# A change to a kernel

A Trainium2 kernel in raw Bass. Each change is traced through the code before it is run; then its result is given, and at the end why.

## The inputs

From the reference program:

~~~python
kernel_name = 'mk_adaln_ffn_d2_seqx_r8_b0f2a8'
~~~

The reference program's inputs, by name, type and shape:

~~~text
x: float32 [128, 32, 512]
itok_B_0_15: int32 [128]
itok_B_0_30: int32 [128]
L0_cond_weights: float32 [16, 32, 32]
L0_ffn_W_base: float32 [512, 512]
L0_ffn_b_base: float32 [512]
L0_ffn_enc0: float32 [32, 512]
L0_ffn_enc1: float32 [8, 512]
L0_ffn_coefs0: float32 [3, 512, 32]
L0_ffn_coefs1: float32 [3, 512, 8]
L0_ffn_mask0: bool [3, 512, 32]
L0_ffn_mask1: bool [3, 512, 8]
L1_cond_weights: float32 [32, 32, 32]
L1_ffn_kernel: bool [512, 512]
L1_ffn_scale: float32 []
~~~

## The kernel

This version passes the check below.

~~~python
from contextlib import ExitStack
import numpy as np
import concourse.bass as bass
from concourse import mybir
from concourse.bass import IndirectOffsetOnAxis
P = 128
SAMPLES, C, T = 128, 32, 512
PER_TILE = P // C
TILES = SAMPLES // PER_TILE
CHUNKS = T // P
KINDS0, KINDS1 = 16, 32
EXPERTS, R0, R1 = 3, 32, 8
R = R0 + R1
HALF = T // 2
QUARTER = T // 4 + 1
ENC_LOW = P // 2
SCALING = 16.0 / 32.0
LAYERS = 2
RING = 4
PAIR = 2
TURNS = TILES // RING
SIDES = ((0, 2), (3, 1))
COEFS = EXPERTS * 2 * R
PACKED = COEFS + COEFS // 4
def fourier_basis():
    t = np.arange(QUARTER, dtype=np.float64)
    f = np.empty((T, QUARTER), np.float64)
    f[0] = 1.0 / np.sqrt(T)
    for k in range(1, (T - 1) // 2 + 1):
        angle = 2.0 * np.pi * ((k * t) % T) / T
        f[2 * k - 1] = np.sqrt(2.0 / T) * np.cos(angle)
        f[2 * k] = np.sqrt(2.0 / T) * np.sin(angle)
    f[T - 1] = np.where(t % 2 == 0, 1.0, -1.0) / np.sqrt(T)
    by_row = f.reshape(P, CHUNKS, QUARTER).astype(np.float32)
    return np.ascontiguousarray(np.stack([by_row[:, list(side)] for side in SIDES]))
def build(nc, x, x_t, sines_in, cosines_in, mix0, w_base, b_base, enc,
          mix1, sign_bits, scale, basis, out):
    f32, f32r, u8 = mybir.dt.float32, mybir.dt.float32r, mybir.dt.uint8
    i32, u32 = mybir.dt.int32, mybir.dt.uint32
    ALU, ACT = mybir.AluOpType, mybir.ActivationFunctionType
    bf16 = mybir.dt.bfloat16
    x_tiles = x.rearrange("(n s) c t -> n (s c) t", s=PER_TILE)
    xt_tiles = x_t
    out_tiles = out.rearrange("(n s) c t -> n (s c) t", s=PER_TILE)
    mix_rows = [mix.rearrange("k c d -> (k c) d") for mix in (mix0, mix1)]
    ctx = ExitStack()
    with ctx:
        def sb(name, shape, dt):
            return ctx.enter_context(nc.sbuf_tensor(name, shape, dt))
        def bank(name):
            return ctx.enter_context(nc.psum_tensor(name, [P, T], f32))
        def sem(name):
            return ctx.enter_context(nc.semaphore(name))
        packed = [sb("packed_sines", [P, PACKED], i32), sb("packed_cosines", [P, PACKED + TILES * LAYERS], i32)]
        coefs = [rows[:, 0:COEFS].bitcast(f32).rearrange("p (e q r) -> p e q r", e=EXPERTS, q=2) for rows in packed]
        masks = [rows[:, COEFS:PACKED].bitcast(u8).rearrange("p (e q r) -> p e q r", e=EXPERTS, q=2) for rows in packed]
        kinds = packed[1][:, PACKED:].rearrange("p (t l) -> p t l", l=LAYERS)
        channel = sb("channel", [P, 1], i32)
        partition = sb("partition", [P, 1], i32)
        row_of = sb("row_of", [P, TILES, LAYERS], i32)
        row_now = sb("row_now", [P, RING, LAYERS], i32)
        gathered = sb("gathered", [P, RING, LAYERS, C], f32)
        mix0_parts = sb("mix0_parts", [P, RING, 2, C], f32r)
        blocks0 = sb("blocks0", [P, RING, 2, P], f32r)
        blocks1 = sb("blocks1", [P, RING, P], f32)
        idle = sb("idle", [P, T], bf16)
        w_sb = sb("w_sb", [P, CHUNKS, T], f32)
        basis_sb = sb("basis_sb", [P, 2, 2, QUARTER], f32)
        masked = sb("masked", [P, 2, EXPERTS, 2, R], f32)
        pair = sb("pair", [P, 2, 2, R], f32)
        decode = sb("decode", [P, 2, 3, 2, ENC_LOW], f32)
        enc_sb = sb("enc_sb", [ENC_LOW, T], f32)
        enc_parts = sb("enc_parts", [P, T], f32r)
        constant2 = sb("constant2", [P, 1], f32)
        sines = sb("sines", [P, 2, QUARTER], f32)
        spectrum = sb("spectrum", [P, T], f32)
        spectrum_high = sb("spectrum_high", [P, T], f32r)
        spectrum_low = sb("spectrum_low", [P, T], f32r)
        bits_sb = sb("bits_sb", [P, CHUNKS, T], u8)
        a_high = sb("a_high", [P, CHUNKS, T], f32r)
        a_low = sb("a_low", [P, CHUNKS, T], f32r)
        b_sign = sb("b_sign", [P, CHUNKS, T], f32r)
        ident = sb("ident", [P, P], f32)
        bias = sb("bias", [P, T], f32)
        scale_sb = sb("scale_sb", [P, 1], f32)
        warm = sb("warm", [P, 1], f32)
        x_in = sb("x_in", [P, RING, T], f32)
        xt_in = sb("xt_in", [P, RING, T], f32)
        x1 = sb("x1", [P, RING, T], f32)
        xt_high = sb("xt_high", [P, PAIR, T], f32r)
        xt_low = sb("xt_low", [P, PAIR, T], f32r)
        z_high = sb("z_high", [P, PAIR, T], f32r)
        z_low = sb("z_low", [P, PAIR, T], f32r)
        y_high = sb("y_high", [P, PAIR, T], f32r)
        y_low = sb("y_low", [P, PAIR, T], f32r)
        z_ps = [bank(f"z_ps{k}") for k in range(PAIR)]
        f0_ps, f1_ps = bank("f0_ps"), bank("f1_ps")
        a_ps = [bank(f"a_ps{k}") for k in range(CHUNKS)]
        y_ps = a_ps[2:4]
        halves = [slice(half * T // 2, (half + 1) * T // 2) for half in range(2)]
        end_ps = [a_ps[half][:, 0:T // 2] for half in range(2)]
        spectrum_parts = [slice(0, QUARTER), slice(HALF + QUARTER, T), slice(QUARTER, HALF + QUARTER)]
        sine_ps = [sums[:, 0:QUARTER] for sums in (z_ps)]
        cosine_ps = [sums[:, 0:QUARTER] for sums in (f1_ps, f0_ps)]
        partition_ready, channel_ready, row_of_ready = (
            sem("partition_ready"), sem("channel_ready"), sem("row_of_ready"))
        blocks_zero, idle_zero = sem("blocks_zero"), sem("idle_zero")
        w_loaded = [sem(f"w_loaded{c}") for c in range(CHUNKS)]
        packed_loaded = [sem(f"packed_loaded{side}") for side in range(2)]
        basis_loaded = [sem(f"basis_loaded{side}") for side in range(2)]
        enc_loaded, bits_loaded, bias_loaded, scale_loaded = (
            sem("enc_loaded"), sem("bits_loaded"), sem("bias_loaded"), sem("scale_loaded"))
        ident_zero, ident_ready = sem("ident_zero"), sem("ident_ready")
        masked_ready, pair_ready, decode_ready = sem("masked_ready"), sem("pair_ready"), sem("decode_ready")
        enc_zero, decode_zero = sem("enc_zero"), sem("decode_zero")
        negated, sines_done, cosines_done, sines_ready = (
            sem("negated"), sem("sines_done"), sem("cosines_done"), sem("sines_ready"))
        constant_ready, quarters_ready = sem("constant_ready"), sem("quarters_ready")
        enc_high_ready, enc_low_ready = sem("enc_high_ready"), sem("enc_low_ready")
        spectrum_high_ready, spectrum_low_ready = sem("spectrum_high_ready"), sem("spectrum_low_ready")
        a_done, a_high_ready, a_low_ready, b_ready = sem("a_done"), sem("a_high_ready"), sem("a_low_ready"), sem("b_ready")
        x_loaded = [sem(f"x_loaded{s}") for s in range(RING)]
        xt_loaded = [sem(f"xt_loaded{s}") for s in range(RING)]
        stored = [sem(f"stored{s}") for s in range(RING)]
        rows_gathered = [sem(f"rows_gathered{s}") for s in range(RING)]
        rows_named, mix_high_ready, mix_low_ready, expanded = (
            sem("rows_named"), sem("mix_high_ready"), sem("mix_low_ready"), sem("expanded"))
        ended, biased = sem("ended"), sem("biased")
        xt_high_ready, xt_low_ready, fed0 = sem("xt_high_ready"), sem("xt_low_ready"), sem("fed0")
        z_high_ready, z_low_ready, mixed0, x1_ready = (
            sem("z_high_ready"), sem("z_low_ready"), sem("mixed0"), sem("x1_ready"))
        mixed1, y_high_ready, y_low_ready, fed1, out_ready = (
            sem("mixed1"), sem("y_high_ready"), sem("y_low_ready"), sem("fed1"), sem("out_ready"))
        block = ctx.enter_context(nc.Block())
        def load_w(queue, c):
            queue.dma_start(w_sb[:, c, :], w_base[c * P:(c + 1) * P, :]).then_inc(w_loaded[c], 16)
        @block.sync
        def _(sp):
            for rows, rows_in, loaded in zip(packed, (sines_in, cosines_in), packed_loaded):
                sp.dma_start(rows[:, :], rows_in).then_inc(loaded, 16)
            load_w(sp, 0)
            load_w(sp, 1)
            sp.dma_start(bias[:, :], b_base.partition_broadcast(P)).then_inc(bias_loaded, 16)
            sp.dma_start(x_in[:, 0, :], x_tiles[0]).then_inc(x_loaded[0], 16)
            sp.dma_start(xt_in[:, 1, :], xt_tiles[1]).then_inc(xt_loaded[1], 16)
            sp.dma_start(xt_in[:, 2, :], xt_tiles[2]).then_inc(xt_loaded[2], 16)
            sp.dma_start(bits_sb[:, :, :], sign_bits.rearrange("(c p) f -> p c f", p=P)).then_inc(bits_loaded, 16)
            sp.dma_start(scale_sb[:, :], scale.partition_broadcast(P)).then_inc(scale_loaded, 16)
            sp.dma_start(x_in[:, 1, :], x_tiles[1]).then_inc(x_loaded[1], 16)
            sp.dma_start(xt_in[:, 3, :], xt_tiles[3]).then_inc(xt_loaded[3], 16)
            for slot in range(2, RING):
                sp.dma_start(x_in[:, slot, :], x_tiles[slot]).then_inc(x_loaded[slot], 16)
            def load(tile, slot):
                sp.wait_ge(xt_low_ready, tile - RING + 1)
                sp.dma_start(xt_in[:, slot, :], xt_tiles[bass.ds(tile, 1)].rearrange("a p t -> (a p) t")
                             ).then_inc(xt_loaded[slot], 16)
                sp.wait_ge(biased, tile - RING + 1)
                sp.dma_start(x_in[:, slot, :], x_tiles[bass.ds(tile, 1)].rearrange("a p t -> (a p) t")
                             ).then_inc(x_loaded[slot], 16)
            def store(tile, slot):
                sp.wait_ge(out_ready, tile + 1)
                sp.dma_start(out_tiles[bass.ds(tile, 1)].rearrange("a p t -> (a p) t"), x1[:, slot, :]
                             ).then_inc(stored[slot], 16)
            with sp.Fori(0, TURNS - 1) as turn:
                for u in range(RING):
                    load(turn * RING + u + RING, u)
                    store(turn * RING + u, u)
            for tile in range(TILES - RING, TILES - 1):
                store(tile, tile % RING)
            for half, columns in enumerate(halves):
                sp.wait_ge(out_ready, TILES + half)
                sp.dma_start(out_tiles[TILES - 1][:, columns], x1[:, (TILES - 1) % RING, columns]).then_inc(ended, 16)
            for slot in range(RING):
                sp.wait_ge(stored[slot], 16 * len(range(slot, TILES - 1, RING)))
            sp.wait_ge(ended, 32)
        @block.gpsimd
        def _(pool):
            nc.gpsimd.memset(enc_sb[0:ENC_LOW, :], 0.0).then_inc(enc_zero, 1)
            nc.gpsimd.iota(partition[:, :], pattern=[[0, 1]], base=0, channel_multiplier=1).then_inc(partition_ready, 1)
            nc.gpsimd.memset(ident[:, :], 0.0).then_inc(ident_zero, 1)
            pool.wait_ge(ident_zero, 1)
            nc.gpsimd.affine_select(out=ident[:, :], in_=ident[:, :], compare_op=ALU.not_equal, fill=1.0, base=0,
                                    pattern=[[-1, P]], channel_multiplier=1).then_inc(ident_ready, 1)
            nc.gpsimd.memset(blocks0[:, :, :, :].bitcast(f32), 0.0).then_inc(blocks_zero, 1)
            def gather(rows, slot):
                for layer in range(LAYERS):
                    nc.gpsimd.indirect_dma_start(gathered[:, slot, layer, :], None, mix_rows[layer],
                                                 IndirectOffsetOnAxis(rows[:, layer:layer + 1].bitcast(u32), 0)
                                                 ).then_inc(rows_gathered[slot], 16)
            def add_bias(slot, turn):
                pool.wait_ge(x_loaded[slot], 16 * turn + 16)
                nc.gpsimd.tensor_tensor(out=x1[:, slot, :], in0=x_in[:, slot, :], in1=bias[:, :],
                                        op=ALU.add).then_inc(biased, 1)
            def name_rows(tile, slot):
                nc.gpsimd.tensor_copy(row_now[:, slot, :], row_of[:, bass.ds(tile, 1), :].rearrange("p a l -> p (a l)")
                                      ).then_inc(rows_named, 1)
            def prepare(tile, slot, turn, recycled=True, more=True, bias_too=True):
                if more:
                    pool.wait_ge(expanded, 2 * PER_TILE * (tile + 1))
                    name_rows(tile + RING, slot)
                    pool.wait_ge(rows_named, tile + 1)
                if recycled:
                    pool.wait_ge(stored[slot], 16 * turn)
                if not more:
                    pool.wait_ge(xt_low_ready, min(tile + 2, TILES))
                if bias_too:
                    add_bias(slot, turn)
                if more:
                    gather(row_now[:, slot, :], slot)
            pool.wait_ge(channel_ready, 1)
            pool.wait_ge(packed_loaded[1], 16)
            nc.gpsimd.tensor_scalar(row_of[:, :, :], kinds, float(C), channel[:, :], ALU.mult, ALU.add).then_inc(row_of_ready, 1)
            pool.wait_ge(row_of_ready, 1)
            gather(row_of[:, 0, :], 0)
            gather(row_of[:, 1, :], 1)
            pool.wait_ge(bias_loaded, 16)
            pool.wait_ge(a_low_ready, 1)
            add_bias(0, 0)
            gather(row_of[:, 2, :], 2)
            gather(row_of[:, 3, :], 3)
            pool.wait_ge(xt_low_ready, 3)
            add_bias(1, 0)
            for slot in range(RING):
                prepare(slot, slot, 0, recycled=False, bias_too=(slot >= 2))
            with pool.Fori(1, TURNS - 1) as turn:
                for slot in range(RING):
                    prepare(turn * RING + slot, slot, turn)
            for tile in range((TURNS - 1) * RING, TILES):
                prepare(tile, tile % RING, tile // RING, more=(tile + RING < TILES))
        @block.scalar
        def _(act):
            for side in range(2):
                act.dma_start(basis_sb[:, side, :, :], basis[side]).then_inc(basis_loaded[side], 16)
            act.wait_ge(enc_zero, 1)
            act.dma_start(enc_sb[0:R, :], enc).then_inc(enc_loaded, 16)
            act.wait_ge(idle_zero, 1)
            nc.scalar.activation(warm[:, :], idle[:, 0:1], ACT.Copy)
            load_w(act, 2)
            load_w(act, 3)
            act.dma_start(xt_in[:, 0, :], xt_tiles[0]).then_inc(xt_loaded[0], 16)
            def split_mix(slot, turn):
                act.wait_ge(rows_gathered[slot], 16 * LAYERS * (turn + 1))
                nc.scalar.activation(mix0_parts[:, slot, 0, :], gathered[:, slot, 0, :], ACT.Copy).then_inc(mix_high_ready, 1)
            def expand1(slot, tile, recycled=True):
                if recycled:
                    act.wait_ge(mixed1, tile - RING + 1)
                for j in range(PER_TILE):
                    part = slice(j * C, (j + 1) * C)
                    nc.scalar.activation(blocks1[part, slot, part], gathered[part, slot, 1, :], ACT.Copy).then_inc(expanded, 1)
            def expand0(slot, tile):
                act.wait_ge(mix_low_ready, tile + 1)
                for j in range(PER_TILE):
                    part = slice(j * C, (j + 1) * C)
                    nc.scalar.activation(blocks0[part, slot, :, part], mix0_parts[part, slot, :, :].bitcast(f32),
                                         ACT.Copy).then_inc(expanded, 1)
            def high_xt(tile, slot, turn, recycled=True):
                act.wait_ge(xt_loaded[slot], 16 * turn + 16)
                if recycled:
                    act.wait_ge(fed0, tile - 1)
                nc.scalar.activation(xt_high[:, slot % PAIR, :], xt_in[:, slot, :], ACT.Copy).then_inc(xt_high_ready, 1)
            def high_z(tile, slot, recycled=True):
                act.wait_ge(fed0, tile + 1)
                if recycled:
                    act.wait_ge(mixed0, tile - 1)
                nc.scalar.activation(z_high[:, slot % PAIR, :], z_ps[slot % PAIR][:, :], ACT.Copy).then_inc(z_high_ready, 1)
            def high_y(tile, slot, recycled=True):
                act.wait_ge(mixed1, tile + 1)
                if recycled:
                    act.wait_ge(fed1, tile - 1)
                nc.scalar.activation(y_high[:, slot % PAIR, :], y_ps[slot % PAIR][:, :], ACT.Copy).then_inc(y_high_ready, 1)
            def negate(side):
                act.wait_ge(decode_ready, 2 * side + 2)
                nc.scalar.activation(decode[:, side, 2, :, 0:R], decode[:, side, 1, :, 0:R], ACT.Copy, scale=-1.0).then_inc(negated, 1)
            def spectrum_part(n, quarters):
                act.wait_ge(quarters_ready, quarters)
                nc.scalar.activation(spectrum_high[:, spectrum_parts[n]], spectrum[:, spectrum_parts[n]], ACT.Copy, scale=SCALING
                                     ).then_inc(spectrum_high_ready, 1)
            negate(0)
            act.wait_ge(enc_loaded, 16)
            nc.scalar.activation(enc_parts[0:ENC_LOW, :], enc_sb[:, :], ACT.Copy).then_inc(enc_high_ready, 1)
            for n in range(2):
                act.wait_ge(sines_done, n + 1)
                nc.scalar.activation(sines[:, n, :], sine_ps[n], ACT.Copy).then_inc(sines_ready, 1)
            negate(1)
            spectrum_part(0, 1)
            spectrum_part(1, 2)
            spectrum_part(2, 4)
            high_xt(0, 0, 0, recycled=False)
            for k in range(CHUNKS):
                act.wait_ge(a_done, k + 1)
                nc.scalar.activation(a_high[:, k, :], a_ps[k][:, :], ACT.Copy).then_inc(a_high_ready, 1)
            high_xt(1, 1, 0, recycled=False)
            split_mix(0, 0)
            act.wait_ge(blocks_zero, 2)
            high_z(0, 0, recycled=False)
            expand0(0, 0)
            high_xt(2, 2, 0)
            expand1(0, 0, recycled=False)
            split_mix(1, 0)
            high_z(1, 1, recycled=False)
            expand1(1, 1, recycled=False)
            expand0(1, 1)
            def step(tile, u, turn, early=False, last=False, new=True):
                high_y(tile, u, recycled=not early or u >= PAIR)
                if new:
                    split_mix((u + 2) % RING, turn + (u + 2) // RING)
                if last:
                    split_mix((u + 3) % RING, turn + (u + 3) // RING)
                if new:
                    high_xt(tile + 3, (u + 3) % RING, turn + (u + 3) // RING)
                high_z(tile + 2, (u + 2) % RING)
                if new:
                    expand1((u + 2) % RING, tile + 2, recycled=not early or u >= 2)
                    expand0((u + 2) % RING, tile + 2)
                if last:
                    expand1((u + 3) % RING, tile + 3)
                    expand0((u + 3) % RING, tile + 3)
            for u in range(RING):
                step(u, u, 0, early=True)
            with act.Fori(1, TURNS - 1) as turn:
                for u in range(RING):
                    step(turn * RING + u, u, turn)
            step(TILES - 4, 0, TURNS - 1, last=True)
            step(TILES - 3, 1, TURNS - 1, new=False)
            high_y(TILES - 2, 2)
            high_y(TILES - 1, 3)
        @block.vector
        def _(dve):
            nc.vector.memset(idle[:, :], 0.0).then_inc(idle_zero, 1)
            nc.vector.memset(decode[:, :, :, :, :], 0.0).then_inc(decode_zero, 1)
            nc.vector.memset(blocks1[:, :, :], 0.0).then_inc(blocks_zero, 1)
            dve.wait_ge(partition_ready, 1)
            nc.vector.tensor_scalar(channel[:, :], partition[:, :], C - 1, None, ALU.bitwise_and).then_inc(channel_ready, 1)
            for side in range(2):
                dve.wait_ge(packed_loaded[side], 16)
                nc.vector.tensor_tensor(out=masked[:, side, :, :, :], in0=coefs[side], in1=masks[side], op=ALU.mult).then_inc(masked_ready, 1)
                dve.wait_ge(masked_ready, side + 1)
                nc.vector.tensor_tensor(out=pair[:, side, :, :], in0=masked[:, side, 0, :, :], in1=masked[:, side, 1, :, :], op=ALU.add).then_inc(pair_ready, 1)
                dve.wait_ge(pair_ready, side + 1)
                if side == 0:
                    dve.wait_ge(decode_zero, 1)
                for copy in range(2):
                    nc.vector.tensor_tensor(out=decode[:, side, 0:2, copy, 0:R], in0=pair[:, side, :, :], in1=masked[:, side, 2, :, :],
                                            op=ALU.add).then_inc(decode_ready, 1)
            def low_xt(tile, slot, recycled=True):
                dve.wait_ge(xt_high_ready, tile + 1)
                if recycled:
                    dve.wait_ge(fed0, tile - 1)
                nc.vector.tensor_tensor(out=xt_low[:, slot % PAIR, :], in0=xt_in[:, slot, :],
                                        in1=xt_high[:, slot % PAIR, :].bitcast(f32), op=ALU.subtract).then_inc(xt_low_ready, 1)
            def low_mix(tile, slot):
                dve.wait_ge(mix_high_ready, tile + 1)
                nc.vector.tensor_tensor(out=mix0_parts[:, slot, 1, :], in0=gathered[:, slot, 0, :],
                                        in1=mix0_parts[:, slot, 0, :].bitcast(f32), op=ALU.subtract).then_inc(mix_low_ready, 1)
            dve.wait_ge(enc_high_ready, 1)
            nc.vector.tensor_tensor(out=enc_parts[ENC_LOW:, :], in0=enc_sb[:, :], in1=enc_parts[0:ENC_LOW, :].bitcast(f32),
                                    op=ALU.subtract).then_inc(enc_low_ready, 1)
            dve.wait_ge(sines_ready, 1)
            nc.vector.tensor_scalar(constant2[:, :], sines[:, 0, 0:1], 2.0, None, ALU.mult).then_inc(constant_ready, 1)
            dve.wait_ge(constant_ready, 1)
            dve.wait_ge(cosines_done, 1)
            nc.vector.tensor_tensor(out=spectrum[:, 0:QUARTER], in0=cosine_ps[0], in1=sines[:, 0, :], op=ALU.add).then_inc(quarters_ready, 1)
            nc.vector.scalar_tensor_tensor(out=spectrum[:, T - 1:HALF + QUARTER - 1:-1], in0=cosine_ps[0][:, 1:QUARTER - 1], scalar=constant2[:, :],
                                           in1=sines[:, 0, 1:QUARTER - 1], op0=ALU.add, op1=ALU.subtract).then_inc(quarters_ready, 1)
            dve.wait_ge(cosines_done, 2)
            dve.wait_ge(sines_ready, 2)
            nc.vector.scalar_tensor_tensor(out=spectrum[:, HALF:QUARTER - 1:-1], in0=cosine_ps[1][:, 0:QUARTER - 1], scalar=constant2[:, :],
                                           in1=sines[:, 1, 0:QUARTER - 1], op0=ALU.add, op1=ALU.subtract).then_inc(quarters_ready, 1)
            nc.vector.tensor_tensor(out=spectrum[:, HALF + 1:HALF + QUARTER], in0=cosine_ps[1][:, 1:QUARTER], in1=sines[:, 1, 1:QUARTER],
                                    op=ALU.add).then_inc(quarters_ready, 1)
            for n, columns in enumerate(spectrum_parts):
                dve.wait_ge(spectrum_high_ready, n + 1)
                nc.vector.scalar_tensor_tensor(out=spectrum_low[:, columns], in0=spectrum[:, columns], scalar=SCALING,
                                               in1=spectrum_high[:, columns].bitcast(f32), op0=ALU.mult, op1=ALU.subtract
                                               ).then_inc(spectrum_low_ready, 1)
            def low_z(tile, slot, recycled=True):
                dve.wait_ge(z_high_ready, tile + 1)
                if recycled:
                    dve.wait_ge(mixed0, tile - 1)
                nc.vector.tensor_tensor(out=z_low[:, slot % PAIR, :], in0=z_ps[slot % PAIR][:, :],
                                        in1=z_high[:, slot % PAIR, :].bitcast(f32), op=ALU.subtract).then_inc(z_low_ready, 1)
            def low_y(tile, slot, recycled=True):
                dve.wait_ge(y_high_ready, tile + 1)
                if recycled:
                    dve.wait_ge(fed1, tile - 1)
                nc.vector.tensor_tensor(out=y_low[:, slot % PAIR, :], in0=y_ps[slot % PAIR][:, :],
                                        in1=y_high[:, slot % PAIR, :].bitcast(f32), op=ALU.subtract).then_inc(y_low_ready, 1)
            def residual0(tile, slot):
                dve.wait_ge(biased, tile + 1)
                dve.wait_ge(mixed0, tile + 1)
                nc.vector.tensor_tensor(out=x1[:, slot, :], in0=f0_ps[:, :], in1=x1[:, slot, :],
                                        op=ALU.add).then_inc(x1_ready, 1)
            def residual1(tile, slot):
                dve.wait_ge(fed1, tile + 1)
                nc.vector.scalar_tensor_tensor(out=x1[:, slot, :], in0=f1_ps[:, :], scalar=scale_sb[:, 0:1],
                                               in1=x1[:, slot, :], op0=ALU.mult, op1=ALU.add).then_inc(out_ready, 1)
            low_xt(0, 0, recycled=False)
            for k in range(CHUNKS):
                dve.wait_ge(a_high_ready, k + 1)
                nc.vector.tensor_tensor(out=a_low[:, k, :], in0=a_ps[k][:, :], in1=a_high[:, k, :].bitcast(f32),
                                        op=ALU.subtract).then_inc(a_low_ready, 1)
            low_mix(0, 0)
            low_xt(1, 1, recycled=False)
            low_z(0, 0, recycled=False)
            low_xt(2, 2)
            residual0(0, 0)
            low_mix(1, 1)
            low_z(1, 1, recycled=False)
            dve.wait_ge(bits_loaded, 16)
            nc.vector.tensor_scalar(b_sign[:, :, :], bits_sb[:, :, :], 2.0, -1.0, ALU.mult, ALU.add).then_inc(b_ready, 1)
            dve.wait_ge(scale_loaded, 16)
            def step(tile, u, early=False, last=False):
                low_y(tile, u, recycled=not early or u >= PAIR)
                low_mix(tile + 2, (u + 2) % RING)
                if last:
                    low_mix(tile + 3, (u + 3) % RING)
                low_xt(tile + 3, (u + 3) % RING)
                low_z(tile + 2, (u + 2) % RING)
                residual1(tile, u)
                residual0(tile + 1, (u + 1) % RING)
            for u in range(RING):
                step(u, u, early=True)
            with dve.Fori(1, TURNS - 1) as turn:
                for u in range(RING):
                    step(turn * RING + u, u)
            step(TILES - 4, 0, last=True)
            low_y(TILES - 3, 1)
            residual0(TILES - 2, 2)
            low_z(TILES - 1, 3)
            residual1(TILES - 3, 1)
            residual0(TILES - 1, 3)
            low_y(TILES - 2, 2)
            low_y(TILES - 1, 3)
            residual1(TILES - 2, 2)
            for half, columns in enumerate(halves):
                dve.wait_ge(fed1, TILES + half)
                nc.vector.scalar_tensor_tensor(out=x1[:, (TILES - 1) % RING, columns], in0=end_ps[half], scalar=scale_sb[:, 0:1],
                                               in1=x1[:, (TILES - 1) % RING, columns], op0=ALU.mult, op1=ALU.add).then_inc(out_ready, 1)
        @block.tensor
        def _(pe):
            pe.wait_ge(idle_zero, 1)
            def warm_up(count, to=f0_ps):
                for _ in range(count):
                    nc.tensor.matmul(to[:, :], idle[:, 0:P], idle[:, :], start=True, stop=True)
            def turn_w(c, first=False):
                pe.wait_ge(w_loaded[c], 16)
                for k in range(CHUNKS):
                    nc.tensor.matmul(a_ps[k][:, c * P:(c + 1) * P], w_sb[:, c, k * P:(k + 1) * P], ident[:, :],
                                     start=first, stop=False, is_transpose=True, skip_group_check=True)
            warm_up(8)
            def of_basis(to, side, second, done):
                nc.tensor.matmul(to, decode[:, side, 0, :, :], basis_sb[:, side, 0, :], start=True, stop=False)
                nc.tensor.matmul(to, decode[:, side, second, :, :], basis_sb[:, side, 1, :], start=False, stop=True).then_inc(done, 1)
            for side, (to, done) in enumerate(((sine_ps, sines_done), (cosine_ps, cosines_done))):
                pe.wait_ge(decode_ready, 2 * side + 2)
                pe.wait_ge(basis_loaded[side], 16)
                of_basis(to[0], side, 1, done)
                pe.wait_ge(negated, side + 1)
                of_basis(to[1], side, 2, done)
            pe.wait_ge(ident_ready, 1)
            for c in range(CHUNKS):
                turn_w(c, first=(c == 0))
            def high_sum(k):
                nc.tensor.matmul(a_ps[k][:, :], enc_parts[:, k * P:(k + 1) * P], spectrum_high[:, :],
                                 start=False, stop=False, skip_group_check=True)
            def low_sum(k):
                nc.tensor.matmul(a_ps[k][:, :], enc_parts[:, k * P:(k + 1) * P], spectrum_low[:, :],
                                 start=False, stop=True, skip_group_check=True).then_inc(a_done, 1)
            pe.wait_ge(enc_low_ready, 1)
            pe.wait_ge(spectrum_high_ready, 3)
            high_sum(0)
            pe.wait_ge(spectrum_low_ready, 3)
            low_sum(0)
            for k in range(1, CHUNKS):
                high_sum(k)
                low_sum(k)
            def feed0_part(slot, xt, a, k, start=False, stop=False, whole=False):
                for half, columns in enumerate([slice(0, T)] if whole else halves):
                    last = nc.tensor.matmul(z_ps[slot % PAIR][:, columns], xt[:, slot % PAIR, k * P:(k + 1) * P], a[:, k, columns],
                                            start=(start and half == 0), stop=stop, skip_group_check=True)
                return last
            def feed0_first():
                pe.wait_ge(xt_low_ready, 1)
                for k in range(CHUNKS):
                    pe.wait_ge(a_high_ready, k + 1)
                    feed0_part(0, xt_high, a_high, k, start=(k == 0))
                    feed0_part(0, xt_low, a_high, k)
                    if k >= 1:
                        pe.wait_ge(a_low_ready, k)
                        feed0_part(0, xt_high, a_low, k - 1)
                pe.wait_ge(a_low_ready, CHUNKS)
                feed0_part(0, xt_high, a_low, CHUNKS - 1, stop=True).then_inc(fed0, 1)
            def feed0_begin(tile, slot, early=False):
                pe.wait_ge(xt_high_ready, tile + 1)
                if not early:
                    pe.wait_ge(z_low_ready, tile - 1)
                for k in (0, 1):
                    for a in (a_high, a_low):
                        feed0_part(slot, xt_high, a, k, start=(k == 0 and a is a_high))
                pe.wait_ge(xt_low_ready, tile + 1)
                for k in (0, 1):
                    feed0_part(slot, xt_low, a_high, k)
            def feed0_end(slot):
                for k in (2, 3):
                    feed0_part(slot, xt_low, a_high, k, whole=(k == 2))
                    for a in (a_high, a_low):
                        last = feed0_part(slot, xt_high, a, k, stop=(k == 3 and a is a_low))
                last.then_inc(fed0, 1)
            def mix0(tile, slot, first=False):
                pe.wait_ge(expanded, 2 * PER_TILE * (tile + 1))
                pe.wait_ge(z_high_ready, tile + 1)
                if not first:
                    pe.wait_ge(x1_ready, tile)
                for part in range(2):
                    for half, columns in enumerate(halves):
                        nc.tensor.matmul(f0_ps[:, columns], blocks0[:, slot, part, :], z_high[:, slot % PAIR, columns],
                                         start=(part == 0 and half == 0), stop=False, skip_group_check=True)
                pe.wait_ge(z_low_ready, tile + 1)
                for columns in halves:
                    last = nc.tensor.matmul(f0_ps[:, columns], blocks0[:, slot, 0, :], z_low[:, slot % PAIR, columns],
                                            start=False, stop=True, skip_group_check=True)
                last.then_inc(mixed0, 1)
            def mix1(tile, slot, early=False):
                pe.wait_ge(x1_ready, tile + 1)
                if not early:
                    pe.wait_ge(y_low_ready, tile - 1)
                for k in range(CHUNKS):
                    last = nc.tensor.matmul(y_ps[slot % PAIR][:, k * P:(k + 1) * P], x1[:, slot, k * P:(k + 1) * P],
                                            blocks1[:, slot, :], start=True, stop=True)
                last.then_inc(mixed1, 1)
            def feed1(tile, slot, to=f1_ps, columns=halves):
                pe.wait_ge(y_high_ready, tile + 1)
                for k in range(CHUNKS):
                    for n, part in enumerate(columns):
                        nc.tensor.matmul(to[:, halves[n]], y_high[:, slot % PAIR, k * P:(k + 1) * P], b_sign[:, k, part],
                                         start=(k == 0 and n == 0), stop=False, skip_group_check=True)
                pe.wait_ge(y_low_ready, tile + 1)
                for k in range(CHUNKS):
                    for n, part in enumerate(columns):
                        last = nc.tensor.matmul(to[:, halves[n]], y_low[:, slot % PAIR, k * P:(k + 1) * P], b_sign[:, k, part],
                                                start=False, stop=(k == CHUNKS - 1), skip_group_check=True)
                last.then_inc(fed1, 1)
            feed0_first()
            feed0_begin(1, 1, early=True)
            feed0_end(1)
            mix0(0, 0, first=True)
            def step(tile, u, early=False, last=False):
                feed0_begin(tile + 2, (u + 2) % RING)
                mix1(tile, u, early=early)
                if last:
                    mix0(tile + 1, (u + 1) % RING)
                feed0_end((u + 2) % RING)
                if early and u == 0:
                    pe.wait_ge(b_ready, 1)
                else:
                    pe.wait_ge(out_ready, tile)
                feed1(tile, u)
                if not last:
                    mix0(tile + 1, (u + 1) % RING)
            for u in range(RING):
                step(u, u, early=(u < PAIR))
            with pe.Fori(1, TURNS - 1) as turn:
                for u in range(RING):
                    step(turn * RING + u, u)
            step(TILES - 4, 0)
            step(TILES - 3, 1, last=True)
            mix0(TILES - 1, 3)
            mix1(TILES - 2, 2)
            mix1(TILES - 1, 3)
            pe.wait_ge(out_ready, TILES - 2)
            feed1(TILES - 2, 2)
            for half in range(2):
                feed1(TILES - 1, 3, a_ps[half], [halves[half]])
INPUTS = ["x", "x_t", "sines", "cosines", "L0_cond_weights", "L0_ffn_W_base", "L0_ffn_b_base", "enc",
          "L1_cond_weights", "L1_ffn_kernel", "L1_ffn_scale"]
def by_partition(per_rank0, per_rank1):
    both = np.concatenate([np.asarray(per_rank0), np.asarray(per_rank1)], axis=2)
    return both.reshape(EXPERTS, P, CHUNKS, R).transpose(1, 0, 2, 3)
def kinds_by_partition(kind0, kind1):
    both = np.stack([np.asarray(k).reshape(TILES, PER_TILE) for k in (kind0, kind1)], axis=2)
    return np.repeat(both.transpose(1, 0, 2), C, axis=0)
def kernel(**inputs):
    import concourse.bacc as bacc
    from concourse.bass_utils import run_bass_kernel_spmd
    nc = bacc.Bacc("TRN2", target_bir_lowering=False, num_devices=1)
    inputs["x_t"] = np.asarray(inputs["x"]).reshape(TILES, P, CHUNKS, P).transpose(0, 3, 2, 1).reshape(TILES, P, T)
    kinds = kinds_by_partition(inputs["itok_B_0_15"], inputs["itok_B_0_30"])
    inputs["enc"] = np.concatenate([inputs["L0_ffn_enc0"], inputs["L0_ffn_enc1"]])
    parts = (by_partition(inputs["L0_ffn_coefs0"], inputs["L0_ffn_coefs1"]),
             by_partition(inputs["L0_ffn_mask0"], inputs["L0_ffn_mask1"]))
    sines, cosines = ([np.ascontiguousarray(part[:, :, list(side)]).reshape(P, -1).view(np.int32) for part in parts] for side in SIDES)
    inputs["sines"] = np.concatenate(sines, axis=1)
    inputs["cosines"] = np.concatenate(cosines + [kinds.reshape(P, -1)], axis=1)
    arrays = {name: np.ascontiguousarray(inputs[name]) for name in INPUTS}
    arrays["fourier_basis"] = fourier_basis()
    args = [nc.dram_tensor(f"in_{name}", a.shape, mybir.dt.from_np(a.dtype), kind="ExternalInput").ap()
            for name, a in arrays.items()]
    out = nc.dram_tensor("out_x", (SAMPLES, C, T), mybir.dt.float32, kind="ExternalOutput").ap()
    build(nc, *args, out)
    result = run_bass_kernel_spmd(nc, [{f"in_{name}": a for name, a in arrays.items()}], core_ids=[0])
    return result.results[0]["out_x"]
~~~

## The check

Each version is built for the chip and then run in the instruction-level simulator with its race detector on. The run must end, and the outputs must be finite and agree with the reference within bounds. A version can fail by a data race, a semaphore race, a deadlock, NaN or inf, wrong values, a read of memory that it has not written, or a refusal by the build. The simulator fills memory that was never written with NaN and refuses most reads of bytes that still belong to an earlier tile. The race detector takes semaphore waits and drains, with what follows from them, as order. Queue order serves between TensorE's matmuls and transposes, except in the row-tile case below; on another engine it does not order a compute instruction's write after an earlier compute instruction's read, whatever the distance. It also counts as data races, when nothing orders them, two engines on one PSUM bank and 32-partition quadrant, reads included; two matmuls from different row tiles of one tiling mode into one bank and quadrant; and two Pool instructions in which different Q7 cores both read or both write the same 16 partitions, the cores being counted from each operand's start partition. A wait on an engine's compute instruction covers its earlier compute instructions. Most reads of SBUF or PSUM bytes last written under another tensor's name are refused, padding included.

## Change 1, to the kernel above

~~~diff
--- before.py
+++ after.py
@@ -13,7 +13,9 @@
 R = R0 + R1
 HALF = T // 2
 QUARTER = T // 4 + 1
-ENC_LOW = P // 2
+STACK = 3
+STACKED = STACK * R
+ENDS = STACK * R0
 SCALING = 16.0 / 32.0
 LAYERS = 2
 RING = 4
@@ -51,9 +53,10 @@
             return ctx.enter_context(nc.psum_tensor(name, [P, T], f32))
         def sem(name):
             return ctx.enter_context(nc.semaphore(name))
-        packed = [sb("packed_sines", [P, PACKED], i32), sb("packed_cosines", [P, PACKED + TILES * LAYERS], i32)]
+        packed = [sb("packed_sines", [P, PACKED + 3], i32), sb("packed_cosines", [P, PACKED + TILES * LAYERS], i32)]
         coefs = [rows[:, 0:COEFS].bitcast(f32).rearrange("p (e q r) -> p e q r", e=EXPERTS, q=2) for rows in packed]
         masks = [rows[:, COEFS:PACKED].bitcast(u8).rearrange("p (e q r) -> p e q r", e=EXPERTS, q=2) for rows in packed]
+        sign, rest, weight = (packed[0][:, PACKED + n:PACKED + n + 1].bitcast(f32) for n in range(3))
         kinds = packed[1][:, PACKED:].rearrange("p (t l) -> p t l", l=LAYERS)
         channel = sb("channel", [P, 1], i32)
         partition = sb("partition", [P, 1], i32)
@@ -68,14 +71,15 @@
         basis_sb = sb("basis_sb", [P, 2, 2, QUARTER], f32)
         masked = sb("masked", [P, 2, EXPERTS, 2, R], f32)
         pair = sb("pair", [P, 2, 2, R], f32)
-        decode = sb("decode", [P, 2, 3, 2, ENC_LOW], f32)
-        enc_sb = sb("enc_sb", [ENC_LOW, T], f32)
+        decode = sb("decode", [P, 2, 3, P], f32)
+        enc_sb = sb("enc_sb", [P, T], f32)
+        enc_high = sb("enc_high", [P, T], f32r)
         enc_parts = sb("enc_parts", [P, T], f32r)
         constant2 = sb("constant2", [P, 1], f32)
         sines = sb("sines", [P, 2, QUARTER], f32)
         spectrum = sb("spectrum", [P, T], f32)
         spectrum_high = sb("spectrum_high", [P, T], f32r)
-        spectrum_low = sb("spectrum_low", [P, T], f32r)
+        spectrum_parts = sb("spectrum_parts", [P, T], f32r)
         bits_sb = sb("bits_sb", [P, CHUNKS, T], u8)
         a_high = sb("a_high", [P, CHUNKS, T], f32r)
         a_low = sb("a_low", [P, CHUNKS, T], f32r)
@@ -99,7 +103,7 @@
         y_ps = a_ps[2:4]
         halves = [slice(half * T // 2, (half + 1) * T // 2) for half in range(2)]
         end_ps = [a_ps[half][:, 0:T // 2] for half in range(2)]
-        spectrum_parts = [slice(0, QUARTER), slice(HALF + QUARTER, T), slice(QUARTER, HALF + QUARTER)]
+        spectrum_ranges = [slice(0, QUARTER), slice(HALF + QUARTER, T), slice(QUARTER, HALF + QUARTER)]
         sine_ps = [sums[:, 0:QUARTER] for sums in (z_ps)]
         cosine_ps = [sums[:, 0:QUARTER] for sums in (f1_ps, f0_ps)]
         partition_ready, channel_ready, row_of_ready = (
@@ -175,7 +179,8 @@
             sp.wait_ge(ended, 32)
         @block.gpsimd
         def _(pool):
-            nc.gpsimd.memset(enc_sb[0:ENC_LOW, :], 0.0).then_inc(enc_zero, 1)
+            nc.gpsimd.memset(enc_sb[ENDS:, :], 0.0).then_inc(enc_zero, 1)
+            pool.wait_ge(enc_zero, 1)
             nc.gpsimd.iota(partition[:, :], pattern=[[0, 1]], base=0, channel_multiplier=1).then_inc(partition_ready, 1)
             nc.gpsimd.memset(ident[:, :], 0.0).then_inc(ident_zero, 1)
             pool.wait_ge(ident_zero, 1)
@@ -232,7 +237,7 @@
             for side in range(2):
                 act.dma_start(basis_sb[:, side, :, :], basis[side]).then_inc(basis_loaded[side], 16)
             act.wait_ge(enc_zero, 1)
-            act.dma_start(enc_sb[0:R, :], enc).then_inc(enc_loaded, 16)
+            act.dma_start(enc_sb[0:STACKED, :], enc).then_inc(enc_loaded, 16)
             act.wait_ge(idle_zero, 1)
             nc.scalar.activation(warm[:, :], idle[:, 0:1], ACT.Copy)
             load_w(act, 2)
@@ -270,14 +275,14 @@
                 nc.scalar.activation(y_high[:, slot % PAIR, :], y_ps[slot % PAIR][:, :], ACT.Copy).then_inc(y_high_ready, 1)
             def negate(side):
                 act.wait_ge(decode_ready, 2 * side + 2)
-                nc.scalar.activation(decode[:, side, 2, :, 0:R], decode[:, side, 1, :, 0:R], ACT.Copy, scale=-1.0).then_inc(negated, 1)
+                nc.scalar.activation(decode[:, side, 2, 0:STACKED], decode[:, side, 1, 0:STACKED], ACT.Copy, scale=-1.0).then_inc(negated, 1)
             def spectrum_part(n, quarters):
                 act.wait_ge(quarters_ready, quarters)
-                nc.scalar.activation(spectrum_high[:, spectrum_parts[n]], spectrum[:, spectrum_parts[n]], ACT.Copy, scale=SCALING
+                nc.scalar.activation(spectrum_high[:, spectrum_ranges[n]], spectrum[:, spectrum_ranges[n]], ACT.Copy, scale=SCALING
                                      ).then_inc(spectrum_high_ready, 1)
             negate(0)
             act.wait_ge(enc_loaded, 16)
-            nc.scalar.activation(enc_parts[0:ENC_LOW, :], enc_sb[:, :], ACT.Copy).then_inc(enc_high_ready, 1)
+            nc.scalar.activation(enc_high[:, :], enc_sb[:, :], ACT.Copy, scale=sign).then_inc(enc_high_ready, 1)
             for n in range(2):
                 act.wait_ge(sines_done, n + 1)
                 nc.scalar.activation(sines[:, n, :], sine_ps[n], ACT.Copy).then_inc(sines_ready, 1)
@@ -327,7 +332,7 @@
         @block.vector
         def _(dve):
             nc.vector.memset(idle[:, :], 0.0).then_inc(idle_zero, 1)
-            nc.vector.memset(decode[:, :, :, :, :], 0.0).then_inc(decode_zero, 1)
+            nc.vector.memset(decode[:, :, :, :], 0.0).then_inc(decode_zero, 1)
             nc.vector.memset(blocks1[:, :, :], 0.0).then_inc(blocks_zero, 1)
             dve.wait_ge(partition_ready, 1)
             nc.vector.tensor_scalar(channel[:, :], partition[:, :], C - 1, None, ALU.bitwise_and).then_inc(channel_ready, 1)
@@ -339,9 +344,11 @@
                 dve.wait_ge(pair_ready, side + 1)
                 if side == 0:
                     dve.wait_ge(decode_zero, 1)
-                for copy in range(2):
-                    nc.vector.tensor_tensor(out=decode[:, side, 0:2, copy, 0:R], in0=pair[:, side, :, :], in1=masked[:, side, 2, :, :],
-                                            op=ALU.add).then_inc(decode_ready, 1)
+                for part, ranks in ((slice(0, ENDS), slice(0, R0)), (slice(ENDS, STACKED), slice(R0, R))):
+                    shape = [P, 2, STACK, ranks.stop - ranks.start]
+                    nc.vector.tensor_tensor(out=decode[:, side, 0:2, part].rearrange("p q (n r) -> p q n r", n=STACK),
+                                            in0=pair[:, side, :, ranks].unsqueeze(2).broadcast_to(shape),
+                                            in1=masked[:, side, 2, :, ranks].unsqueeze(2).broadcast_to(shape), op=ALU.add).then_inc(decode_ready, 1)
             def low_xt(tile, slot, recycled=True):
                 dve.wait_ge(xt_high_ready, tile + 1)
                 if recycled:
@@ -353,8 +360,8 @@
                 nc.vector.tensor_tensor(out=mix0_parts[:, slot, 1, :], in0=gathered[:, slot, 0, :],
                                         in1=mix0_parts[:, slot, 0, :].bitcast(f32), op=ALU.subtract).then_inc(mix_low_ready, 1)
             dve.wait_ge(enc_high_ready, 1)
-            nc.vector.tensor_tensor(out=enc_parts[ENC_LOW:, :], in0=enc_sb[:, :], in1=enc_parts[0:ENC_LOW, :].bitcast(f32),
-                                    op=ALU.subtract).then_inc(enc_low_ready, 1)
+            nc.vector.scalar_tensor_tensor(out=enc_parts[:, :], in0=enc_sb[:, :], scalar=rest, in1=enc_high[:, :].bitcast(f32),
+                                           op0=ALU.mult, op1=ALU.subtract).then_inc(enc_low_ready, 1)
             dve.wait_ge(sines_ready, 1)
             nc.vector.tensor_scalar(constant2[:, :], sines[:, 0, 0:1], 2.0, None, ALU.mult).then_inc(constant_ready, 1)
             dve.wait_ge(constant_ready, 1)
@@ -368,9 +375,9 @@
                                            in1=sines[:, 1, 0:QUARTER - 1], op0=ALU.add, op1=ALU.subtract).then_inc(quarters_ready, 1)
             nc.vector.tensor_tensor(out=spectrum[:, HALF + 1:HALF + QUARTER], in0=cosine_ps[1][:, 1:QUARTER], in1=sines[:, 1, 1:QUARTER],
                                     op=ALU.add).then_inc(quarters_ready, 1)
-            for n, columns in enumerate(spectrum_parts):
+            for n, columns in enumerate(spectrum_ranges):
                 dve.wait_ge(spectrum_high_ready, n + 1)
-                nc.vector.scalar_tensor_tensor(out=spectrum_low[:, columns], in0=spectrum[:, columns], scalar=SCALING,
+                nc.vector.scalar_tensor_tensor(out=spectrum_parts[:, columns], in0=spectrum[:, columns], scalar=weight,
                                                in1=spectrum_high[:, columns].bitcast(f32), op0=ALU.mult, op1=ALU.subtract
                                                ).then_inc(spectrum_low_ready, 1)
             def low_z(tile, slot, recycled=True):
@@ -449,8 +456,8 @@
                                      start=first, stop=False, is_transpose=True, skip_group_check=True)
             warm_up(8)
             def of_basis(to, side, second, done):
-                nc.tensor.matmul(to, decode[:, side, 0, :, :], basis_sb[:, side, 0, :], start=True, stop=False)
-                nc.tensor.matmul(to, decode[:, side, second, :, :], basis_sb[:, side, 1, :], start=False, stop=True).then_inc(done, 1)
+                nc.tensor.matmul(to, decode[:, side, 0, :], basis_sb[:, side, 0, :], start=True, stop=False)
+                nc.tensor.matmul(to, decode[:, side, second, :], basis_sb[:, side, 1, :], start=False, stop=True).then_inc(done, 1)
             for side, (to, done) in enumerate(((sine_ps, sines_done), (cosine_ps, cosines_done))):
                 pe.wait_ge(decode_ready, 2 * side + 2)
                 pe.wait_ge(basis_loaded[side], 16)
@@ -460,20 +467,11 @@
             pe.wait_ge(ident_ready, 1)
             for c in range(CHUNKS):
                 turn_w(c, first=(c == 0))
-            def high_sum(k):
-                nc.tensor.matmul(a_ps[k][:, :], enc_parts[:, k * P:(k + 1) * P], spectrum_high[:, :],
-                                 start=False, stop=False, skip_group_check=True)
-            def low_sum(k):
-                nc.tensor.matmul(a_ps[k][:, :], enc_parts[:, k * P:(k + 1) * P], spectrum_low[:, :],
+            pe.wait_ge(enc_low_ready, 1)
+            pe.wait_ge(spectrum_low_ready, 3)
+            for k in range(CHUNKS):
+                nc.tensor.matmul(a_ps[k][:, :], enc_parts[:, k * P:(k + 1) * P], spectrum_parts[:, :],
                                  start=False, stop=True, skip_group_check=True).then_inc(a_done, 1)
-            pe.wait_ge(enc_low_ready, 1)
-            pe.wait_ge(spectrum_high_ready, 3)
-            high_sum(0)
-            pe.wait_ge(spectrum_low_ready, 3)
-            low_sum(0)
-            for k in range(1, CHUNKS):
-                high_sum(k)
-                low_sum(k)
             def feed0_part(slot, xt, a, k, start=False, stop=False, whole=False):
                 for half, columns in enumerate([slice(0, T)] if whole else halves):
                     last = nc.tensor.matmul(z_ps[slot % PAIR][:, columns], xt[:, slot % PAIR, k * P:(k + 1) * P], a[:, k, columns],
@@ -576,6 +574,11 @@
 def by_partition(per_rank0, per_rank1):
     both = np.concatenate([np.asarray(per_rank0), np.asarray(per_rank1)], axis=2)
     return both.reshape(EXPERTS, P, CHUNKS, R).transpose(1, 0, 2, 3)
+def by_group():
+    table = np.zeros((P, 3), np.float32)
+    for start, ranks in ((0, R0), (ENDS, R1)):
+        table[start:start + STACK * ranks] = np.repeat(np.array([[1, 0, 0], [-1, -1, 0], [-1, 0, SCALING]], np.float32), ranks, axis=0)
+    return table
 def kinds_by_partition(kind0, kind1):
     both = np.stack([np.asarray(k).reshape(TILES, PER_TILE) for k in (kind0, kind1)], axis=2)
     return np.repeat(both.transpose(1, 0, 2), C, axis=0)
@@ -585,11 +588,11 @@
     nc = bacc.Bacc("TRN2", target_bir_lowering=False, num_devices=1)
     inputs["x_t"] = np.asarray(inputs["x"]).reshape(TILES, P, CHUNKS, P).transpose(0, 3, 2, 1).reshape(TILES, P, T)
     kinds = kinds_by_partition(inputs["itok_B_0_15"], inputs["itok_B_0_30"])
-    inputs["enc"] = np.concatenate([inputs["L0_ffn_enc0"], inputs["L0_ffn_enc1"]])
+    inputs["enc"] = np.concatenate([inputs["L0_ffn_enc0"]] * STACK + [inputs["L0_ffn_enc1"]] * STACK)
     parts = (by_partition(inputs["L0_ffn_coefs0"], inputs["L0_ffn_coefs1"]),
              by_partition(inputs["L0_ffn_mask0"], inputs["L0_ffn_mask1"]))
     sines, cosines = ([np.ascontiguousarray(part[:, :, list(side)]).reshape(P, -1).view(np.int32) for part in parts] for side in SIDES)
-    inputs["sines"] = np.concatenate(sines, axis=1)
+    inputs["sines"] = np.concatenate(sines + [by_group().view(np.int32)], axis=1)
     inputs["cosines"] = np.concatenate(cosines + [kinds.reshape(P, -1)], axis=1)
     arrays = {name: np.ascontiguousarray(inputs[name]) for name in INPUTS}
     arrays["fourier_basis"] = fourier_basis()
~~~

### Trace

1. The hunks, in order.
 - Constants: `ENC_LOW` goes. `STACK = 3`, `STACKED = 120` and `ENDS = 96` come.
 - `packed[0]` grows by 3 int32 columns, viewed as `sign`, `rest`, `weight`.
 - `decode` becomes [P, 2, 3, 128] and `enc_sb` becomes [P, T]. `enc_high` is new. `spectrum_low` becomes the tensor `spectrum_parts`, and the list of slices becomes `spectrum_ranges`.
 - Pool: the memset now covers `enc_sb[96:]`, followed by a wait on `enc_zero`.
 - ACT: the `enc` DMA covers 120 rows, `negate` covers 120 columns, and `enc_high` is written with `scale=sign`.
 - DVE: the decode adds are broadcast. `enc_parts` and `spectrum_parts` come from `scalar_tensor_tensor` with pointer scalars.
 - PE: one matmul per `k` replaces `high_sum` and `low_sum`; the wait on `spectrum_high_ready` goes.
 - Host: `by_group`, stacked `enc`, wider `sines`.

2. Packed widths. `COEFS` = 3·2·40 = 240 and `PACKED` = 240 + 60 = 300. On the host, each partition holds 240 floats, 240 mask bytes (60 words) and 3 floats viewed as int32, so 303, equal to `PACKED + 3`. The views at columns 300, 301 and 302 are 4-byte to 4-byte bitcasts of shape [P, 1]. `coefs` and `masks` stop at 300, so they are untouched.

3. Table rows. For `start = 0` with 32 ranks, rows 0–31 hold (1, 0, 0), rows 32–63 (-1, -1, 0) and rows 64–95 (-1, 0, 0.5). For `start = 96` with 8 ranks, rows 96–103, 104–111 and 112–119 repeat that pattern. Rows 120–127 are zero. The host `enc` has 3·32 + 3·8 = 120 rows in the same order.

4. Does decode place its columns the same way? The first add writes `part` 0:96, rearranged as `(n r)` with n = 3 and r = 32, from ranks 0:32. The second writes 96:120 with r = 8 from ranks 32:40. Both sources are [P, 2, ranks], unsqueezed to [P, 2, 1, ranks] and broadcast to [P, 2, 3, ranks], matching the output shape. Column c of decode becomes output partition c, so spectrum row c carries the rank that `enc` row c carries. Columns 120–127 stay zero from the memset, and `negate` leaves them zero in plane 2.

5. Is the add encodable? Each operand has dim 0 plus three free dims, for example steps (40, 0, 1) with counts (2, 3, 32). The Trainium skill, on DVE scalar operands, names the layout `s3s3d3_tt` with three 3-D patterns; if the count is of the free dims, three fit. Its SBUF page says partitions are carried by dim 0 alone and every later dim is an element step, which holds here. The middle step of 0 is only on inputs, so every output element is named once.

6. Counts on `decode_ready`. There were two adds per side by `copy`; there are two per side by `part`. The waits `2 * side + 2` on ACT and PE still mean both adds: 2, then 4. The `decode_zero` wait still precedes the first add, and a 2·3·128 shape equals the old 2·3·2·64 in elements.

7. Algebra. Group 0: `enc_high` = high, and `enc_parts` = 0·enc − high = −high. Group 1: `enc_high` = −high, and `enc_parts` = −enc + high = −low. Group 2: `enc_high` = −high, and `enc_parts` = 0 + high = high. `spectrum_parts` is −S_high, −S_high and 0.5·S − S_high = S_low. The contraction gives high·S_high + low·S_high + high·S_low. Only low·low is missing, a term of second order in the rounding. `feed0_part` drops the same kind of term, and its size follows from both factors being rounding remainders. The signs come out positive.

8. Rows 120–127. `enc_sb` is 0 there by the memset, `sign` is 0, decode columns are 0, so spectrum rows are 0. Every product is 0 and finite; no NaN reaches the contraction. `constant2` for those rows is 2·0.

9. Who writes `enc_sb`? The memset covers 96–127 and the DMA 0–119, together all 128. They overlap on 96–119, and ACT does `act.wait_ge(enc_zero, 1)` before issuing the DMA. The `enc_high` activation follows `enc_loaded` 16, so it reads completed bytes. DVE reads `enc_sb` after `enc_high_ready`, which covers both.

10. Pool neighbours. The memset starts at partition 96, so by the check's counting its first two cores write 96–127, while `iota` from partition 0 writes those with other cores. Does anything order them? `pool.wait_ge(enc_zero, 1)` stands between them. The semaphore gets its single increment from the memset, so no other increment can meet the wait. Later Pool instructions follow it too.

11. Is `sign` loaded when ACT reads it? ACT has no direct wait on `packed_loaded[0]`. `negate(0)` waits for `decode_ready` 2, and DVE waited `packed_loaded[0]` at 16 before producing it. That chain orders the load before the read. `rest` and `weight` are read on DVE after the same wait.

12. Legality of the scalars. The Trainium skill's ScalarE page lets scale be a `[128,1]` pointer operand; bias stays immediate for `Copy`. The DVE forms take fp32 pointer scalars in SBUF, and all operands start at partition 0, so the two-SBUF-input quadrant hazard does not arise. Both matmul operands remain f32r, each written by an instruction with f32r output.

13. PE waits after the removed block. `enc_low_ready` 1 is DVE's full write of `enc_parts`. `spectrum_low_ready` 3 covers all three column ranges: 0:129, 385:512 and 129:385, which sum to 512. Does losing `spectrum_high_ready` 3 expose a PSUM reuse? `z_ps` was read by ACT for `sines`, and `f1_ps` and `f0_ps` by DVE. DVE's third low part waited for `spectrum_high_ready` 3, which ACT posted after its sine copies, and DVE's own reads precede it with `quarters_ready` 4 awaited by ACT. So PE's later writes to these banks stay ordered.

14. PSUM flags and `a_done`. `turn_w` starts each bank at c = 0, and the new matmul uses `start=False` over all 512 columns, adding once. Four increments for k = 0..3 match ACT's waits 1 to 4. No cycle forms: DVE's first wait here is `enc_high_ready`, posted by ACT after `negate(0)` and the `enc` DMA, neither of which needs later DVE work.

15. Names and space. Every old use of the list now says `spectrum_ranges`: in `spectrum_part`, and in the DVE loop. No use of `ENC_LOW` or `spectrum_low` remains. SBUF grows by 2048 + 12 bytes per partition on a total of roughly 120 KiB, far from the limit.

16. Weighing. No fault was followed to a failure. The riskiest new access is the read of `sign` on ACT, closed by `act.wait_ge(decode_ready, 2 * side + 2)` through DVE's `packed_loaded` wait; next is the offset Pool memset, closed by `pool.wait_ge(enc_zero, 1)`. A small residual risk is a builder objection to the broadcast add or to `Copy` with a pointer scale. The forecast is a pass.

Verdict before the run: it passes the check (chance of passing: 89 in 100).

### Result

The version passed the check.

## Why change 1 passed

A near version failed with a data race:

~~~text
RaceCondition: Serialization hazard (Pool instruction with Q7 core 0 writing SBUF partitions 96-111 then Pool instruction with Q7 core 6 writing SBUF partitions 96-111): the earlier instruction is Pool instruction #5 and engine Pool is only synchronized with Pool instructions through #4 when the current instruction issues; two Q7 cores both reading, or both writing, the same 16 SBUF partitions at the same time can corrupt data and hang the Pool engine (seen on trn2 hardware). Make the Pool engine wait for the earlier instruction's completion before it issues the current one.
Earlier instruction:
[cut]
~~~

From that version to this one:

~~~diff
--- before.py
+++ after.py
@@ -181,4 +181,5 @@
         def _(pool):
             nc.gpsimd.memset(enc_sb[ENDS:, :], 0.0).then_inc(enc_zero, 1)
+            pool.wait_ge(enc_zero, 1)
             nc.gpsimd.iota(partition[:, :], pattern=[[0, 1]], base=0, channel_multiplier=1).then_inc(partition_ready, 1)
             nc.gpsimd.memset(ident[:, :], 0.0).then_inc(ident_zero, 1)
~~~

The easiest place to break is the start of the Pool stream. The change moves the memset to `enc_sb[ENDS:, :]`, which is partitions 96 to 127. The check counts Q7 cores from the operand's start partition, so core 0 writes 96-111 and core 1 writes 112-127. The next instruction, `iota` into `partition[:, :]`, starts at partition 0, so its cores 6 and 7 write those same two groups. Different tensors do not help, since the hazard concerns SBUF partitions, and Pool program order does not hold the cores together.

The line that keeps it right is `pool.wait_ge(enc_zero, 1)` between them. The near version differs by that line alone, and its message names the pair: core 0 on 96-111, then core 6 on 96-111. The 112-127 pair is not named, but follows from the same count. The rule is stated by the message and the check.

In the earlier kernel the memset was `enc_sb[0:ENC_LOW, :]`, from partition 0 over 64 partitions, so cores 0 to 3 met the same groups as in the `iota` and no wait was needed.

The stacked arithmetic also holds: the three groups give high·S_high, low·S_high and high·S_low, and only low·low is dropped.

The trace in hindsight. Step 10 decided it: it counted cores from partition 96, set them against the `iota` from partition 0, and found the wait between. Recounted: 303 packed words, 120 stacked rows, two `decode_ready` increments per side, column ranges of 129, 127 and 256 summing to 512.

Step 5 rested partly on a guess about how the three-pattern layout counts free dims, and step 16 left open a builder objection to the broadcast add or to `Copy` with a pointer scale. The pass settles both for the build and simulator; a chip run is not run. Step 16 put the `sign` read ahead of the Pool memset as the riskiest access, while the near version shows a failure at the memset; no run removed the order behind `sign`.

To carry over. When a change moves a Pool compute operand to another start partition, recount which Q7 core serves each 16-partition group in it and in the neighbouring Pool instructions, and look for a completion wait wherever different cores both write, or both read, one group.
